# A change to a kernel

A Trainium2 kernel in raw Bass. Each change is traced through the code before it is run; then its result is given, and at the end why.

## The inputs

From the reference program:

~~~python
kernel_name = 'mk_seq_preln_d1_jaxref_r8_afb540'
_drawn_inputs = setup_inputs
def setup_inputs(seed: int=0):
    np.random.seed(seed)
    _w = jnp.asarray
    def _L0_attn_setup():
        import jax, jax.numpy as jnp
        import numpy as np
        DIM = 128
        HEADS = 16
        HEAD_DIM = 64
        key = jax.random.key(seed)
        ks = jax.random.split(key, 6)
        inner = HEADS * HEAD_DIM
        s = 0.02
        return {'x': jax.random.normal(ks[0], (2, 256, DIM), dtype=jnp.float32), 'Wq': jax.random.normal(ks[1], (DIM, inner), dtype=jnp.float32) * s, 'Wk': jax.random.normal(ks[2], (DIM, inner), dtype=jnp.float32) * s, 'Wv': jax.random.normal(ks[3], (DIM, inner), dtype=jnp.float32) * s, 'Wo': jax.random.normal(ks[4], (inner, DIM), dtype=jnp.float32) * s, 'bo': jax.random.normal(ks[5], (DIM,), dtype=jnp.float32) * s}
    _L0_attn_in = _L0_attn_setup()
    def _L0_ffn_setup():
        import jax, jax.numpy as jnp
        import numpy as np
        B, S, D_IN, D_OUT = (16, 512, 128, 128)
        ACT_BITS = 8
        QB = float(2 ** (ACT_BITS - 1) - 1)
        key = jax.random.key(seed)
        k1, k2, k3 = jax.random.split(key, 3)
        x = jax.random.normal(k1, (B, S, D_IN), dtype=jnp.float32)
        ternary_weight = jax.random.randint(k2, (D_OUT, D_IN), 0, 3, dtype=jnp.int32)
        bias = jax.random.normal(k3, (D_OUT,), dtype=jnp.float32)
        act_scale = (jnp.max(jnp.abs(x)) / QB).astype(jnp.float32)
        return {'x': x, 'ternary_weight': ternary_weight, 'bias': bias, 'act_scale': act_scale}
    _L0_ffn_in = _L0_ffn_setup()
    _d = {'L0_attn_x': _L0_attn_in['x'], 'L0_attn_Wq': _L0_attn_in['Wq'], 'L0_attn_Wk': _L0_attn_in['Wk'], 'L0_attn_Wv': _L0_attn_in['Wv'], 'L0_attn_Wo': _L0_attn_in['Wo'], 'L0_attn_bo': _L0_attn_in['bo'], 'L0_ffn_ternary_weight': _L0_ffn_in['ternary_weight'], 'L0_ffn_bias': _L0_ffn_in['bias'], 'L0_ffn_act_scale': _L0_ffn_in['act_scale']}
    _x0 = _d['L0_attn_x']
    _d['L0_attn_x'] = jax.random.normal(jax.random.fold_in(jax.random.key(seed), 1), (1, 2048, 128), dtype=_x0.dtype)
    del _x0
    return _d
def setup_inputs(seed=0):
    import zlib
    import numpy as np
    out = dict(_drawn_inputs(seed))
    spreads = {}
    factors = {'L0_attn_Wq': 8.0,
     'L0_attn_Wk': 8.0,
     'L0_attn_Wv': 4.546,
     'L0_attn_Wo': 4.562,
     'L0_attn_bo': 3.103}
    for name, (base, spread) in spreads.items():
        noise = np.random.default_rng([zlib.crc32(name.encode()), seed]).standard_normal(out[name].shape)
        drawn = base * np.exp(spread * noise) if base else spread * noise
        out[name] = jnp.asarray(drawn.astype(out[name].dtype))
    for name, factor in factors.items():
        out[name] = (out[name] * factor).astype(out[name].dtype)
    return out
~~~

## The kernel

This version passes the check below. Parts that the changes do not touch are left out, as marked.

~~~python
from contextlib import ExitStack
import numpy as np
import concourse.bass as bass
from concourse import mybir
F32 = mybir.dt.float32
F32R = mybir.dt.float32r
I32 = mybir.dt.int32
ALU = mybir.AluOpType
ACT = mybir.ActivationFunctionType
AX = mybir.AxisListType
P = 128
SEQ, DIM = 2048, 128
HEADS, HEAD = 16, 64
PAIRS = HEADS // 2
BLOCK = 512
BLOCKS = SEQ // BLOCK
TILES = SEQ // P
PER_BLOCK = BLOCK // P
UNITS = sum(PER_BLOCK * (b + 1) for b in range(BLOCKS))
ITEMS = 2 * UNITS
AHEAD = 44
RING = 5
FIRST = 8
SPLIT = 31
SHARED = {2, 3}
SMALLEST_N = 256
MASKED = -1e30
LOWEST = -3e38
SCALE = 1.0 / 8.0
EPS = 1e-5
QB = 127.0
ROUND = 1.5 * 2.0 ** 23
HI, LO = 0, 1
A, B = 0, 1
UNIT = [(b, j) for b in range(BLOCKS) for j in range(PER_BLOCK * (b + 1))]
ITEM = [(b, h, r, ch) for b in range(BLOCKS) for h in (A, B) for r in range(PER_BLOCK) for ch in range(b + 1)]
UNIT0 = [UNIT.index((b, 0)) for b in range(BLOCKS)]
ITEM_END = [max(k for k, it in enumerate(ITEM) if it[0] == b) + 1 for b in range(BLOCKS)]
FIRST_EVENTS = {
# ... lines 40 to 44 left out
}
EVENTS = {
    1: ("v", 0, 6), 2: ("sum", -1, 3), 4: ("out", -1, 3), 5: ("k", 1, 0), 6: ("sum", 0, 0), 8: ("shift", 0, 2),
    9: ("k", 1, 1), 10: ("v", 0, 7), 11: ("q", 1, 0), 12: ("out", 0, 0), 13: ("q", 1, 1), 14: ("sum", 0, 1),
    16: ("v", 1, 0), 17: ("k", 1, 2), 18: ("out", 0, 1), 19: ("shift", 0, 3), 20: ("v", 1, 1), 21: ("q", 1, 2),
    22: ("v", 1, 2), 24: ("v", 1, 3), 25: ("k", 1, 3), 26: ("sum", 0, 2), 28: ("v", 1, 4),
    29: ("q", 1, 3), 30: ("out", 0, 2), 31: ("shift", 1, 0), 32: ("shift", 1, 1), 33: ("v", 1, 5),
}
LAST_EVENTS = {
    27: ("qturn", 0, 0), 28: ("prod", 0, 0), 34: ("qturn", 0, 1), 36: ("prod", 0, 1), 46: ("qturn", 0, 2),
    48: ("prod", 0, 2), 49: ("qturn", 0, 3), 50: ("prod", 0, 3),
}
LAST_ROOTS = {18: (0,), 26: (1,), 34: (2,), 45: (3,)}
LAST_WORK = {
    16: ("measure", 0), 19: ("invert", 0), 21: ("measure", 1), 22: ("round", 0), 24: ("clip", 0), 27: ("invert", 1),
    29: ("round", 1), 31: ("clip", 1), 32: ("measure", 2), 35: ("invert", 2), 37: ("round", 2), 39: ("clip", 2),
    45: ("measure", 3), 46: ("invert", 3), 47: ("round", 3), 48: ("clip", 3),
}
LAST_HELP = {
    20: ("normalise", 0), 23: ("probe", 0), 28: ("normalise", 1), 30: ("probe", 1), 36: ("normalise", 2),
    38: ("probe", 2), 46: ("normalise", 3), 47: ("probe", 3),
}
PER_PAIR = {"k": BLOCKS, "q": BLOCKS, "v": TILES // 4, "shift": BLOCKS, "sum": BLOCKS, "out": BLOCKS,
            "qturn": 0, "prod": 0}
EVENT_KINDS = tuple(PER_PAIR)
BEFORE = [
    ("ln", 0), ("split", 0), ("stats", 1), ("turn", 0), ("stats", 2), ("k", 0), ("roots", 1), ("q", 0), ("v", 0),
    ("end", "k", 0), ("norm", 1), ("end", "q", 0), ("turn", 1), ("v", 1), ("k", 1), ("tw", 0), ("items", 0, 4),
    ("warm", 0), ("q", 1), ("items", 4, 8), ("end", "k", 1), ("turn", 2), ("shift", 0), ("end", "q", 1),
    ("turn", 3), ("k", 2), ("items", 8, 10), ("q", 2), ("items", 10, 12), ("end", "k", 2), ("unit", 0),
    ("items", 12, 14), ("v", 2), ("end", "q", 2), ("items", 14, 16), ("unit", 1), ("items", 16, 18), ("values", 0),
    ("items", 18, 20), ("v", 3), ("items", 20, 22), ("unit", 2), ("items", 22, 24), ("values", 1),
    ("items", 24, 26), ("shift", 1), ("unit", 3), ("items", 26, 28), ("k", 3), ("items", 28, 30), ("values", 2),
# ... lines 78 to 83 left out
EARLY_ITEMS = list(range(8))
FIRST_BANK = {("k", 0): "max_0", ("q", 0): "max_1", ("k", 1): "st_1b", ("q", 1): "o", ("q", 2): "o"}
BESIDE = [e for e in BEFORE if FIRST_BANK.get(e) == "o"]
POOL_HELPS = [e for e in BEFORE if e in [(kind, c) for kind in "kq" for c in range(2, BLOCKS)]]
class Pair:
    def __init__(self, index):
        self.index = index
    def __add__(self, n):
        return Pair(self.index + n)
    @property
    def parity(self):
        return self.index % 2
    @property
    def exists(self):
        return 0 <= self.index < PAIRS
    @property
    def is_first(self):
        return self.index == 0
    @property
    def is_last(self):
        return self.index == PAIRS - 1
    def count(self, per_pair, c):
        value = per_pair * self.index + c
        return value if value > 0 else None
def wait(eng, sem, value):
    if value is not None:
        eng.wait_ge(sem, value)
def at_step(pair, s):
    return (pair + 1, s - UNITS) if s >= UNITS else (pair, s)
def events_at(pair, s):
    now, u = at_step(pair, s)
    table = FIRST_EVENTS if now.is_first else EVENTS
    if u in table:
        kind, rel, arg = table[u]
        if (now + rel).exists and not (kind == "v" and (now + rel).parity):
            return [(kind, now + rel, arg)]
    if pair.is_last and s in LAST_EVENTS:
        kind, rel, arg = LAST_EVENTS[s]
        return [(kind, pair, arg)]
    return []
def items_at(pair, s):
    now, u = at_step(pair, s)
    found = []
    for k in (2 * u + AHEAD, 2 * u + AHEAD + 1):
        of, k = (now + 1, k - ITEMS) if k >= ITEMS else (now, k)
        if of.exists:
            found.append((of, k))
    return found
def first_column(b, j):
    return P * max(0, j - PER_BLOCK * b)
def build(nc, x, wq, wk, wv, wo, bo, tw, fbias, ascale, out):
    with ExitStack() as ctx:
        def sb(name, shape, dt=F32):
            return ctx.enter_context(nc.sbuf_tensor(name, shape, dt))
        def ps(name, shape):
            return ctx.enter_context(nc.psum_tensor(name, shape, F32))
        def sem(name):
            return ctx.enter_context(nc.semaphore(name))
        x_sb = sb("x_sb", [P, TILES, DIM])
# ... lines 143 to 146 left out
        wo_sb = [sb(f"wo_{i}", [P, DIM]) for i in range(2)]
# ... lines 148 to 152 left out
        probs = [sb(f"probs_{i}", [P, 2, BLOCK]) for i in range(RING)]
        acc = [sb(f"acc_{i}", [P, 2, BLOCK]) for i in range(2)]
# ... lines 155 to 158 left out
        o_raw = sb("o_raw", [P, BLOCK])
        o_norm = sb("o_norm", [P, BLOCK])
        rec = sb("rec", [P, BLOCK // 32])
        recip = sb("recip", [P, BLOCK])
        yT = sb("yT", [P, SEQ])
        ident = sb("ident", [P, P])
        mask_qk = sb("mask_qk", [P, P])
        ones = sb("ones", [P, HEAD])
# ... lines 167 to 178 left out
        st_ps = [ps(f"st_{i}", [P, 2, BLOCK]) for i in range(2)]
        max_ps = [ps(f"max_{i}", [P, BLOCK]) for i in range(2)]
        o_ps = ps("o_ps", [P, BLOCK])
        misc = ps("misc", [P, BLOCK])
# ... lines 183 to 206 left out
        filled = {k: sem(f"filled_{k}") for k in PER_PAIR}
        drained = {k: sem(f"drained_{k}") for k in PER_PAIR}
# ... lines 209 to 215 left out
        probs_done = sem("probs_done")
        diagonal_done = sem("diagonal_done")
        values_done = sem("values_done")
        acc_shared = sem("acc_shared")
        acc_pool = sem("acc_pool")
        o_copied = sem("o_copied")
# ... lines 222 to 230 left out
        ACC_POOL = [PER_BLOCK * (b + 1) - 1 for b in range(BLOCKS)]
        ACC_POOL0 = [sum(ACC_POOL[:b]) for b in range(BLOCKS)]
        ACC_POOL_PAIR = sum(ACC_POOL)
        QY_DMAS = 16 * 4
        def is_shared(pair, b):
            return b in SHARED or (pair.is_last and b == BLOCKS - 1)
        def shared_count(pair, b, n):
            blocks = [c for c in sorted(SHARED) if c < b]
            return pair.count(sum(ACC_POOL[c] for c in SHARED), sum(ACC_POOL[c] for c in blocks) + n)
        def acc_ready(eng, pair, b):
            if is_shared(pair, b):
                wait(eng, acc_shared, shared_count(pair, b, ACC_POOL[b]))
            wait(eng, acc_pool, pair.count(ACC_POOL_PAIR, ACC_POOL0[b] + ACC_POOL[b]))
        def wait_probs(eng, pair, u):
            b, j = UNIT[u]
            if j < PER_BLOCK * b:
                wait(eng, probs_done, pair.count(UNITS, u + 1))
            else:
                wait(eng, diagonal_done, pair.count(TILES, j + 1))
        def probs_summed(eng, pair, u):
            b, j = UNIT[u]
            if is_shared(pair, b):
                wait(eng, acc_shared, shared_count(pair, b, max(j, 1)))
            wait(eng, acc_pool, pair.count(ACC_POOL_PAIR, ACC_POOL0[b] + max(j, 1)))
        def normalise(eng, ts):
            for t in ts:
                ins = eng.tensor_scalar(xn[:, t, :], x_sb[:, t, :], mean_var[:, t, 0:1], inv[:, t:t + 1],
                                        ALU.subtract, ALU.mult)
            return ins
        def split_weights(eng, pair):
            wait(eng, wraw_in, pair.count(40, 40 if pair.parity else 48))
            wait(eng, filled["q"], pair.count(BLOCKS, 0))
            if not pair.parity:
                wait(eng, filled["v"], pair.count(TILES // 4, 0))
            n = slice(0, 2) if pair.parity else slice(0, 4)
            eng.tensor_copy(w_split[:, HI, n, :], w_raw[:, n, :]).then_inc(w_hi, 1)
            wait(eng, w_hi, pair.count(1, 1))
            eng.tensor_tensor(w_split[:, LO, n, :], w_raw[:, n, :], w_split[:, HI, n, :].bitcast(F32),
                              ALU.subtract).then_inc(w_done, 1)
        def lows(kind, pair, arg):
            at = slice(BLOCK * arg, BLOCK * (arg + 1))
            his = (kx if kind == "k" else qx)[pair.parity]
            to = ky[pair.parity] if kind == "k" else his
            a, b = (slice(0, HEAD), slice(HEAD, P)) if kind == "k" else (slice(HEAD, P), slice(0, HEAD))
            return ((to[A][a, at], his[A][0:HEAD, at].bitcast(F32), slice(0, HEAD)),
                    (to[B][b, at], his[B][HEAD:P, at].bitcast(F32), slice(HEAD, P)))
        def unit_before(pair, u, n):
            return (pair, u - n) if u >= n else (pair + -1, u - n + UNITS)
        def prev_event(pair, s):
            for t in range(s - 1, s - 1 - UNITS, -1):
                got = events_at(pair, t) if t >= 0 else events_at(pair + -1, t + UNITS)
                if got and got[0][0] not in ("qturn", "prod"):
                    return got[0]
        def before_prev(n):
            for e in reversed(BEFORE[:n]):
                if e[0] in EVENT_KINDS and FIRST_BANK.get(e) == FIRST_BANK.get(BEFORE[n]):
                    return e[0], Pair(0), e[1]
        def bank(kind, pair, arg):
            named = {"max_0": max_ps[0], "max_1": max_ps[1], "st_1b": st_ps[1][:, 1, :], "o": o_ps}
            return named[FIRST_BANK[kind, arg]] if pair.is_first and (kind, arg) in FIRST_BANK else misc
        def last_bank(kind, arg):
            if kind == "out":
                return o_ps if arg == BLOCKS - 1 else misc
            return max_ps[("qturn", "prod").index(kind)]
        def spare(e):
            n = POOL_HELPS.index(e)
            return yT[:, BLOCK * n:BLOCK * (n + 1)]
        def helped_tiles(b):
            return range(PER_BLOCK * b + (2 if b == BLOCKS - 1 else 0), PER_BLOCK * (b + 1))
        def item_bank(pair, k):
            if pair.is_first and k in EARLY_ITEMS:
                return (max_ps[0], max_ps[1], st_ps[0][:, 0, :], st_ps[0][:, 1, :])[k % 4], 4
            return max_ps[k % 2], 2
        def event_gone(pe, kind, pair, arg):
            if kind == "sum":
                wait(pe, o_scaled, pair.count(BLOCKS, arg + 1))
            elif pair.is_first and (kind, arg) in POOL_HELPS:
                pe.wait_ge(spare_full, POOL_HELPS.index((kind, arg)) + 1)
            else:
                wait(pe, drained[kind], pair.count(PER_PAIR[kind], arg + 1))
        block = ctx.enter_context(nc.Block())
        def all_steps(step):
            for n in range(PAIRS):
                for s in range(FIRST, FIRST + UNITS if n < PAIRS - 1 else max(LAST_EVENTS) + 2):
                    step(Pair(n), s)
        @block.sync
        def _(sp):
            def load_qkv(pair):
                for n, w in enumerate((wq, wk)):
                    sp.dma_start(w_raw[:, n, :], w.rearrange("k (n c) -> k n c", c=P)[:, pair.index, :]
                                 ).then_inc(wraw_in, 16)
                if not pair.parity:
                    sp.dma_start(w_raw[:, 2:4, :].rearrange("k n c -> k (n c)"),
                                 wv.rearrange("k (n c) -> k n c", c=2 * P)[:, pair.index // 2, :]).then_inc(wraw_in, 16)
            def move_v(pair):
                wait(sp, values_done, pair.count(UNITS, UNIT0[BLOCKS - 1] + 1))
                sp.dma_start(v_sb[1][:, :, :], xn[:, :, :]).then_inc(v_moved, 16)
            def load_wo(pair):
                sp.dma_start(wo_sb[pair.parity][:, :], wo.rearrange("(n p) d -> p n d", p=P)[:, pair.index, :]
                             ).then_inc(wo_in[pair.parity], 16)
            def double_k(pair, c):
                wait(sp, hi_done["k"], pair.count(2 * BLOCKS, 2 * c + 2))
                at = slice(BLOCK * c, BLOCK * (c + 1))
                ka, kb = kx[pair.parity]
                sp.dma_start(ka[HEAD:P, at].bitcast(F32), ka[0:HEAD, at].bitcast(F32)).then_inc(k_twice[c], 16)
                sp.dma_start(kb[0:HEAD, at].bitcast(F32), kb[HEAD:P, at].bitcast(F32)).then_inc(k_twice[c], 16)
# ... lines 337 to 392 left out
        def _(pe):
            def project(kind, pair, c):
                n = "qk".index(kind)
                at = slice(BLOCK * c, BLOCK * (c + 1))
                if c == 0:
                    wait(pe, w_done, pair.count(1, 1))
                to = bank(kind, pair, c)
                pe.matmul(to[:, :], w_split[:, HI, n, :], xT[HI][:, at], start=True, stop=False)
                pe.matmul(to[:, :], w_split[:, HI, n, :], xT[LO][:, at], start=False, stop=False)
                pe.matmul(to[:, :], w_split[:, LO, n, :], xT[HI][:, at], start=False, stop=True
                          ).then_inc(filled[kind], 1)
            def project_v(pair, n):
                if n == 0:
                    wait(pe, w_done, pair.count(1, 1))
                for half in range(2):
                    at = slice(P * (2 * n + half), P * (2 * n + half + 1))
                    to = misc[:, 2 * P * half:2 * P * (half + 1)]
                    w_hi2, w_lo2 = (w_split[:, part, 2:4, :].rearrange("p n c -> p (n c)") for part in (HI, LO))
                    pe.matmul(to, xT[HI][:, at], w_hi2, start=True, stop=False, skip_group_check=True)
                    pe.matmul(to, xT[HI][:, at], w_lo2, start=False, stop=False, skip_group_check=True)
                    mm = pe.matmul(to, xT[LO][:, at], w_hi2, start=False, stop=True, skip_group_check=True)
                mm.then_inc(filled["v"], 1)
            def event(kind, pair, arg, before):
                if kind in ("qturn", "prod"):
                    pe.wait_ge(max_taken, PAIRS * ITEMS)
                    wait(pe, drained[kind], arg or None)
                    if kind == "prod":
                        pe.wait_ge(drained["qturn"], arg + 1)
                elif before and not (kind == "out" and pair.is_last and arg == BLOCKS - 1):
                    event_gone(pe, *before)
                if kind in ("k", "q"):
                    project(kind, pair, arg)
                elif kind == "v":
                    project_v(pair, arg)
                elif kind == "shift":
                    wait(pe, row_max_done, pair.count(BLOCKS, arg + 1))
                    pe.transpose(misc[0:2 * PER_BLOCK, 0:P], row_max[arg % 2][:, :], ident[:, :]
                                 ).then_inc(filled["shift"], 1)
                elif kind == "sum":
                    acc_ready(pe, pair, arg)
                    pe.matmul(misc[0:HEAD, :], ones[:, :], acc[arg % 2][:, A, :], start=True, stop=True)
                    pe.matmul(misc[HEAD:P, :], ones[:, :], acc[arg % 2][:, B, :], start=True, stop=True
                              ).then_inc(filled["sum"], 1)
                elif kind == "out" and pair.is_last:
                    pe.wait_ge(drained["out"], BLOCKS * (PAIRS - 2) + arg + 1)
                    to = last_bank(kind, arg)
                    if arg == BLOCKS - 1:
                        pe.wait_ge(o_copied, BLOCKS * PAIRS)
                    for r in range(PER_BLOCK):
                        at = slice(P * r, P * (r + 1))
                        pe.matmul(to[:, at], yT[:, BLOCK * arg:BLOCK * (arg + 1)][:, at], ident[:, :],
                                  start=(r == 0), stop=False, skip_group_check=True)
                    pe.wait_ge(o_scaled, BLOCKS * (PAIRS - 1) + arg + 1)
                    if arg == 0:
                        wait(pe, wo_in[pair.parity], wo_loads(pair))
                    for r in range(PER_BLOCK):
                        at = slice(P * r, P * (r + 1))
                        mm = pe.matmul(to[:, at], o_norm[:, at], wo_sb[pair.parity][:, :], start=False, stop=True,
                                       skip_group_check=True)
                    mm.then_inc(filled["out"], 1)
                elif kind == "out":
                    wait(pe, o_scaled, pair.count(BLOCKS, arg + 1))
                    if arg == 0:
                        wait(pe, wo_in[pair.parity], wo_loads(pair))
                    pe.matmul(misc[:, :], wo_sb[pair.parity][:, :], o_norm[:, :], start=True, stop=True
                              ).then_inc(filled["out"], 1)
                elif kind == "qturn":
                    pe.wait_ge(quant_done, arg + 1)
                    for r in range(PER_BLOCK):
                        mm = pe.transpose(last_bank(kind, arg)[:, P * r:P * (r + 1)], quant[arg % 2][:, P * r:P * (r + 1)], ident[:, :])
                    mm.then_inc(filled[kind], 1)
                elif kind == "prod":
                    pe.wait_ge(twt_done, 1)
                    for r in range(PER_BLOCK):
                        mm = pe.matmul(last_bank(kind, arg)[:, P * r:P * (r + 1)], quantT[:, P * r:P * (r + 1)], twT[:, :],
                                       start=True, stop=True, skip_group_check=True)
                    mm.then_inc(filled[kind], 1)
            def wo_loads(pair):
                return 16 * (pair.index // 2 + 1)
            def item(pair, k):
                b, h, r, ch = ITEM[k]
                if h == A and r == 0 and ch == 0:
                    wait(pe, drained["q"], pair.count(BLOCKS, b + 1))
                    wait(pe, k_twice[b], pair.count(32, 32))
                to, ago = item_bank(pair, k)
# ... lines 478 to 482 left out
            def scores(pair, u):
                b, j = UNIT[u]
                if j == 0:
                    wait(pe, drained["k"], pair.count(BLOCKS, b + 1))
                    wait(pe, qy_in[b % 2], pair.count(2 * QY_DMAS, (b // 2 + 1) * QY_DMAS))
                of, v = unit_before(pair, u, 2)
# ... lines 489 to 491 left out
                for h in (A, B):
# ... lines 493 to 496 left out
                    mm = pe.matmul(to[:, c0:BLOCK], ky[pair.parity][h][:, keys], qy[b % 2][h][:, c0:BLOCK],
                                   start=False, stop=True, skip_group_check=True)
                mm.then_inc(scores_done, 1)
            def values(pair, u):
                b, j = UNIT[u]
                if j == 0:
                    if not pair.parity:
                        wait(pe, drained["v"], pair.count(TILES // 4, PER_BLOCK // 2 * (b + 1)))
                    elif b == 0:
                        wait(pe, v_moved, pair.count(8, 8))
                    wait(pe, o_copied, pair.count(BLOCKS, b))
                wait_probs(pe, pair, u)
                c0 = first_column(b, j)
                last = j == PER_BLOCK * (b + 1) - 1
                for h in (A, B):
                    mm = pe.matmul(o_ps[HEAD * h:HEAD * (h + 1), c0:BLOCK],
                                   v_sb[pair.parity][:, j, HEAD * h:HEAD * (h + 1)],
                                   probs[u % RING][:, h, c0:BLOCK], start=(j == 0), stop=last,
                                   skip_group_check=True)
                mm.then_inc(values_done, 1)
            pe.wait_ge(consts, 1)
            for n, e in enumerate(BEFORE):
                if e[0] == "turn":
                    c = e[1]
                    pe.wait_ge(xn_done, c + 1)
                    if c == 2:
                        pe.wait_ge(twt_done, 1)
                    elif c == 3:
                        pe.wait_ge(drained["k"], 2)
                    for r in range(PER_BLOCK):
                        mm = pe.transpose(st_ps[c // 2][:, c % 2, P * r:P * (r + 1)], xn[:, PER_BLOCK * c + r, :],
                                          ident[:, :])
                    mm.then_inc(xt_turned, 1)
                elif e[0] == "items":
                    pe.wait_ge(xlo_done, 2)
                    pe.wait_ge(drained["k"], 1)
                    for k in range(e[1], e[2]):
                        item(Pair(0), k)
# ... lines 535 to 551 left out
                elif e[0] == "tw":
                    pe.wait_ge(tw_done, 1)
                    pe.transpose(st_ps[1][:, 0, 0:P], tw_f[:, :], ident[:, :]).then_inc(twt_turned, 1)
            pe.wait_ge(consts, 4)
            def step(pair, s):
# ... lines 557 to 561 left out
                if now.exists:
                    scores(now, u)
                if not u % 2:
                    for of, k in found:
                        item(of, k)
                    for ago in (2, 1):
                        of, v = unit_before(now, u, ago)
                        if of.exists and (now.exists or u == 0):
                            values(of, v)
                for kind, of, arg in events_at(pair, s):
                    event(kind, of, arg, prev_event(pair, s))
            all_steps(step)
        @block.scalar
        def _(act):
            def event(kind, pair, arg):
                at = slice(BLOCK * arg, BLOCK * (arg + 1))
                if kind in ("k", "q"):
                    wait(act, filled[kind], pair.count(BLOCKS, arg + 1))
                    to = (kx if kind == "k" else qx)[pair.parity]
                    x = bank(kind, pair, arg)
                    act.copy(to[A][0:HEAD, at], x[0:HEAD, :]).then_inc(hi_done[kind], 1)
                    act.copy(to[B][HEAD:P, at], x[HEAD:P, :]).then_inc(hi_done[kind], 1)
                elif kind == "v":
                    wait(act, filled["v"], pair.count(TILES // 4, arg + 1))
                    tiles = slice(2 * arg, 2 * arg + 2)
                    both = misc.rearrange("p (t n c) -> p t n c", t=2, n=2)
                    act.copy(v_sb[0][:, tiles, :], both[:, :, 0, :])
                    wait(act, v_moved, pair.count(8, 0))
                    act.copy(xn[:, tiles, :], both[:, :, 1, :]).then_inc(drained["v"], 1)
                elif kind == "shift":
                    wait(act, qy_in[arg % 2], pair.count(2 * QY_DMAS, (arg // 2) * QY_DMAS))
                    wait(act, filled["shift"], pair.count(BLOCKS, arg + 1))
                    act.mul(shift[arg % 2][:, :], misc[0:2 * PER_BLOCK, 0:P], -1.0).then_inc(drained["shift"], 1)
                elif kind == "qturn":
                    act.wait_ge(filled["qturn"], arg + 1)
                    wait(act, filled["prod"], arg or None)
                    act.copy(quantT[:, :], last_bank(kind, arg)[:, :]).then_inc(drained["qturn"], 1)
            def take_root(ts, n):
                act.wait_ge(var_done, n)
                act.activation(root[:, ts], mean_var[:, ts, 1], ACT.Sqrt, bias=eps[:, :], scale=0.25
                               ).then_inc(root_done, 1)
            def help_normalise(b):
                act.wait_ge(inv_done, b + 1)
                for t in helped_tiles(b):
                    ins = act.activation(xn[:, t, :], x_sb[:, t, :], ACT.Identity, bias=drift[:, t:t + 1],
                                         scale=inv[:, t:t + 1])
                ins.then_inc(xn_helped, 1)
            def probe(b):
                act.wait_ge(round_done, b + 1)
                wait(act, quant_done, b or None)
                ts = slice(PER_BLOCK * b, PER_BLOCK * (b + 1))
                act.activation(unclipped[:, :], xn[:, ts, :].rearrange("p t d -> p (t d)"), ACT.Identity,
                               bias=unround[:, :], scale=scale_used[:, :]).then_inc(probe_done, 1)
# ... lines 615 to 624 left out
            def copy_out(pair, b):
                wait(act, values_done, pair.count(UNITS, UNIT0[b] + PER_BLOCK * (b + 1)))
                wait(act, o_scaled, pair.count(BLOCKS, b))
                act.copy(o_raw[:, :], o_ps[:, :]).then_inc(o_copied, 1)
            def unit(now, u):
                for b in range(BLOCKS):
                    of = now if b < BLOCKS - 1 else now + -1
                    if u == (UNIT0[b] + PER_BLOCK * (b + 1) + 1) % UNITS and of.exists:
                        copy_out(of, b)
                if now.exists:
                    exp(now, u)
# ... lines 636 to 673 left out
        def _(dve):
            def event(kind, pair, arg):
                at = slice(BLOCK * arg, BLOCK * (arg + 1))
                if kind in ("k", "q"):
                    for h, (to, hi, rows) in enumerate(lows(kind, pair, arg)):
                        wait(dve, hi_done[kind], pair.count(2 * BLOCKS, 2 * arg + h + 1))
                        ins = dve.tensor_tensor(to, bank(kind, pair, arg)[rows, :], hi, ALU.subtract)
                    ins.then_inc(drained[kind], 1)
                elif kind == "out":
                    wait(dve, filled["out"], pair.count(BLOCKS, arg + 1))
                    if pair.is_last:
                        add_attention(arg)
                    elif pair.index == PAIRS - 2:
                        dve.scalar_tensor_tensor(out=yT[:, at], in0=misc[:, :], scalar=bo_sb, in1=yT[:, at],
                                                 op0=ALU.add, op1=ALU.add).then_inc(drained["out"], 1)
                    else:
                        dve.tensor_tensor(yT[:, at], misc[:, :], yT[:, at], ALU.add).then_inc(drained["out"], 1)
                elif kind == "prod":
                    ts = slice(PER_BLOCK * arg, PER_BLOCK * (arg + 1))
                    dve.wait_ge(filled["prod"], arg + 1)
                    dve.tensor_tensor(xn[:, ts, :], last_bank(kind, arg).rearrange("p (t d) -> p t d", d=DIM), x_sb[:, ts, :],
                                      ALU.add).then_inc(drained["prod"], 1)
            def turn_sums(pair, b):
                wait(dve, filled["sum"], pair.count(BLOCKS, b + 1))
                dve.transpose(recip[:, :], misc[:, :]).then_inc(drained["sum"], 1)
            def invert_sums(pair, b):
                wait(dve, drained["sum"], pair.count(BLOCKS, b + 1))
                dve.reciprocal(rec[:, :], recip[:, 0:BLOCK:32]).then_inc(rec_done, 1)
            def spread_sums(pair, b):
                wait(dve, rec_done, pair.count(BLOCKS, b + 1))
                dve.transpose(misc[:, :], rec[:, :].rearrange("p (s o) -> p s o", o=1).to_broadcast(
                    (P, BLOCK // 32, 32))).then_inc(spread_done, 1)
            def divide(pair, b):
                wait(dve, spread_done, pair.count(BLOCKS, b + 1))
                wait(dve, o_copied, pair.count(BLOCKS, b + 1))
                wait(dve, filled["out"], pair.count(BLOCKS, b))
                dve.tensor_tensor(o_norm[:, :], o_raw[:, :], misc[:, :], ALU.mult).then_inc(o_scaled, 1)
            def item(pair, k):
                b, h, r, ch = ITEM[k]
# ... lines 713 to 723 left out
                                             in1=mask_qk[:, :], scale=1.0, scalar=LOWEST, op0=ALU.add, op1=ALU.max,
                                             accum_out=part_max[:, b, row, b + 1:b + 2]).then_inc(max_taken, 1)
                if k + 1 == ITEM_END[b]:
                    wait(dve, max_taken, pair.count(ITEMS, k + 1))
                    wait(dve, filled["shift"], pair.count(BLOCKS, b - 1))
                    dve.tensor_reduce(row_max[b % 2][:, :], part_max[:, b, :, 0:b + 2], AX.X, ALU.max
                                      ).then_inc(row_max_done, 1)
            def add_up_shared(pair, u):
                b, j = UNIT[u]
                if j == 0:
                    return
                c0 = first_column(b, j)
                to = acc[b % 2][:, B, :]
                wait_probs(dve, pair, u)
                if j == 1:
                    wait(dve, filled["sum"], pair.count(BLOCKS, b - 1))
                    dve.tensor_tensor(to, probs[(u - 1) % RING][:, B, :], probs[u % RING][:, B, :],
                                      ALU.add).then_inc(acc_shared, 1)
                else:
                    wait(dve, acc_shared, shared_count(pair, b, j - 1))
                    dve.tensor_tensor(to[:, c0:BLOCK], to[:, c0:BLOCK], probs[u % RING][:, B, c0:BLOCK],
                                      ALU.add).then_inc(acc_shared, 1)
            def unit(now, u):
                of, v = unit_before(now, u, 1)
                if of.exists and is_shared(of, UNIT[v][0]):
                    add_up_shared(of, v)
            steps = [0]
            def link(ins):
                steps[0] += 1
                ins.then_inc(chain, 1)
                dve.wait_ge(chain, steps[0])
            def add_stats(ts):
                for t in ts:
                    ins = dve.bn_stats(stats[:, t, :], x_sb[:, t, :])
                link(ins)
            def aggregate(ts):
                for t in ts:
                    ins = dve.bn_aggr(mean_var[:, t, :], stats[:, t, :])
                ins.then_inc(var_done, 1)
            def measure(ts):
                add_stats(ts)
                aggregate(ts)
# ... lines 766 to 774 left out
            def block_tiles(b):
                return range(PER_BLOCK * b, PER_BLOCK * (b + 1))
            def add_attention(b):
                ts = block_tiles(b)
                x2 = x_sb[:, ts.start:ts.stop, :]
                dve.tensor_tensor(x2, last_bank("out", b).rearrange("p (t d) -> p t d", d=DIM), x2, ALU.add
                                  ).then_inc(drained["out"], 1)
            def measure_again(b):
                dve.wait_ge(drained["out"], BLOCKS * (PAIRS - 1) + b + 1)
                measure(block_tiles(b))
                if b == BLOCKS - 1:
                    clear_quant(b)
            def invert_again(b):
                for n, bs in enumerate(bs for t, bs in sorted(LAST_ROOTS.items())):
                    if bs[0] == b:
                        ts = slice(PER_BLOCK * b, PER_BLOCK * (bs[-1] + 1))
                        invert_roots(range(ts.start, ts.stop), 2 + n + 1)
                        dve.scalar_tensor_tensor(out=drift[:, ts], in0=mean_var[:, ts, 0], scalar=-1.0,
                                                 in1=inv[:, ts], op0=ALU.mult, op1=ALU.mult
                                                 ).then_inc(inv_done, len(bs))
            def clear_quant(b):
                if b >= 2:
                    dve.wait_ge(filled["qturn"], b - 1)
                dve.wait_ge(w_done, PAIRS)
                dve.memset(quant[b % 2][:, :], 0.0)
            def round_off(b):
                ts = block_tiles(b)
                own = [t for t in ts if t not in helped_tiles(b)]
                def added(ts):
                    x = xn[:, ts[0]:ts[-1] + 1, :].rearrange("p t d -> p (t d)")
                    return dve.tensor_scalar(x, x, per_scale[:, :], ROUND, ALU.mult, ALU.add)
                if own:
                    link(normalise(dve, own))
                    added(own)
                else:
                    clear_quant(b)
                dve.wait_ge(xn_helped, b + 1)
                added(helped_tiles(b)).then_inc(round_done, 1)
                dve.wait_ge(round_done, b + 1)
            def clip(b):
                ts = block_tiles(b)
                xq = xn[:, ts.start:ts.stop, :].rearrange("p t d -> p (t d)")
                link(dve.tensor_scalar(clipped[:, :], xq, ROUND, QB, ALU.subtract, ALU.min))
                link(dve.tensor_scalar(clipped[:, :], clipped[:, :], -QB, scale_used[:, :], ALU.max, ALU.mult))
                link(dve.tensor_scalar(clipped[:, :], clipped[:, :], 1e4, -1e4, ALU.min, ALU.max))
                number = unclipped[:, :].bitcast(I32)
                dve.wait_ge(probe_done, b + 1)
                link(dve.tensor_tensor(number, unclipped[:, :], unclipped[:, :], ALU.is_equal))
                dve.copy_predicated(quant[b % 2][:, :], number, clipped[:, :]).then_inc(quant_done, 1)
                x2 = x_sb[:, ts.start:ts.stop, :]
                bias = fbias_sb[:, :].rearrange("p (o d) -> p o d", o=1).to_broadcast((P, PER_BLOCK, DIM))
                link(dve.tensor_tensor(x2, x2, bias, ALU.add))
            dve.memset(eps[:, :], EPS / 4)
            dve.memset(ones[:, :], 1.0)
            link(dve.memset(part_max[:, :, :, :], LOWEST))
            dve.memset(warm[:, :], 0.0).then_inc(dconsts, 1)
            for e in BEFORE:
                if e[0] == "ln" and e[1] == 0:
                    dve.wait_ge(x_in[0], 16)
# ... lines 834 to 891 left out
                    work, b = LAST_WORK.get(s, (None, None))
                    if work == "measure":
                        measure_again(b)
                    elif work == "invert":
                        invert_again(b)
                    elif work == "round":
                        round_off(b)
                    elif work == "clip":
                        clip(b)
            all_steps(step)
        @block.gpsimd
        def _(pool):
            did = [0]
            def link(ins):
                did[0] += 1
                ins.then_inc(pool_chain, 1)
                pool.wait_ge(pool_chain, did[0])
            link(pool.memset(ident[:, :], 0.0))
            pool.affine_select(out=ident[:, :], in_=ident[:, :], compare_op=ALU.not_equal, fill=1.0, base=0,
# ... lines 911 to 916 left out
            def constant_rows(i):
                link(pool.memset(qy[i][A][HEAD:P, :].bitcast(F32), 0.0))
                link(pool.memset(qy[i][B][0:HEAD, :].bitcast(F32), 0.0))
                link(pool.memset(ky[i][A][HEAD:P, :].bitcast(F32), 1.0))
                pool.memset(ky[i][B][0:HEAD, :].bitcast(F32), 1.0).then_inc(consts, 1)
            pool.wait_ge(w_done, 1)
            constant_rows(0)
# ... lines 924 to 926 left out
            link(pool.tensor_copy(tw_f[:, :], tw_i[:, :]))
            pool.tensor_scalar(tw_f[:, :], tw_f[:, :], -1.0, None, ALU.add).then_inc(tw_done, 1)
            pool.wait_ge(tw_done, 1)
            for c in range(2, BLOCKS):
# ... lines 931 to 936 left out
            def mask_diagonal(pair, u):
                b, j = UNIT[u]
                if j < PER_BLOCK * b:
                    return
                tile = probs[u % RING][:, :, first_column(b, j):first_column(b, j) + P]
                wait(pool, probs_done, pair.count(UNITS, u + 1))
                wait(pool, diagonal_done, pair.count(TILES, j))
                pool.affine_select(out=tile, in_=tile, compare_op=ALU.is_ge, fill=0.0, base=0,
                                   pattern=[[0, 2], [1, P]], channel_multiplier=-1).then_inc(diagonal_done, 1)
            def add_up(pair, u):
                b, j = UNIT[u]
                if j == 0:
                    return
                c0 = first_column(b, j)
                n = ACC_POOL0[b] + j
                wait_probs(pool, pair, u)
                heads = slice(A, B) if is_shared(pair, b) else slice(A, B + 1)
                to = acc[b % 2][:, heads, :]
                if j == 1:
                    wait(pool, filled["sum"], pair.count(BLOCKS, b - 1))
                    if c0:
                        pool.tensor_tensor(to[:, :, 0:c0], probs[(u - 1) % RING][:, heads, 0:c0],
                                           ones[:, 0:1].rearrange("p (h n) -> p h n", h=1).to_broadcast((P, 2, c0)),
                                           ALU.mult)
                    pool.tensor_tensor(to[:, :, c0:BLOCK], probs[(u - 1) % RING][:, heads, c0:BLOCK],
                                       probs[u % RING][:, heads, c0:BLOCK], ALU.add).then_inc(acc_pool, 1)
                else:
                    wait(pool, acc_pool, pair.count(ACC_POOL_PAIR, n - 1))
                    pool.tensor_tensor(to[:, :, c0:BLOCK], to[:, :, c0:BLOCK], probs[u % RING][:, heads, c0:BLOCK],
                                       ALU.add).then_inc(acc_pool, 1)
            for n, e in enumerate(BEFORE):
                if e[0] == "unit":
# ... lines 969 to 987 left out
            def step(pair, s):
                now, u = at_step(pair, s)
                if now.exists:
                    mask_diagonal(now, u)
                    add_up(now, u)
                if u == SPLIT and (now + 2).exists:
                    split_weights(pool, now + 2)
            all_steps(step)
_INS = ["L0_attn_x", "L0_attn_Wq", "L0_attn_Wk", "L0_attn_Wv", "L0_attn_Wo", "L0_attn_bo",
        "L0_ffn_ternary_weight", "L0_ffn_bias", "L0_ffn_act_scale"]
def kernel(**inputs):
# ... lines 999 to 1002 left out
    for name in _INS:
# ... lines 1004 to 1007 left out
        args.append(nc.dram_tensor(f"in_{name}", a.shape, mybir.dt.from_np(a.dtype), kind="ExternalInput").ap())
    args.append(nc.dram_tensor("out", (1, SEQ, DIM), F32, kind="ExternalOutput").ap())
# ... lines 1010 to 1012 left out
~~~

## The check

Each version is built for the chip and then run in the instruction-level simulator with its race detector on. The run must end, and the outputs must be finite and agree with the reference within bounds. A version can fail by a data race, a semaphore race, a deadlock, NaN or inf, wrong values, a read of memory that it has not written, or a refusal by the build. The simulator fills memory that was never written with NaN and refuses most reads of bytes that still belong to an earlier tile. The race detector takes semaphore waits and drains, with what follows from them, as order. Queue order serves between TensorE's matmuls and transposes, except in the row-tile case below; on another engine it does not order a compute instruction's write after an earlier compute instruction's read, whatever the distance. It also counts as data races, when nothing orders them, two engines on one PSUM bank and 32-partition quadrant, reads included; two matmuls from different row tiles of one tiling mode into one bank and quadrant; and two Pool instructions in which different Q7 cores both read or both write the same 16 partitions, the cores being counted from each operand's start partition. A wait on an engine's compute instruction covers its earlier compute instructions. Most reads of SBUF or PSUM bytes last written under another tensor's name are refused, padding included.

## Change 1, to the kernel above

~~~diff
--- before.py
+++ after.py
@@ -51,21 +51,24 @@
     29: ("q", 1, 3), 30: ("out", 0, 2), 31: ("shift", 1, 0), 32: ("shift", 1, 1), 33: ("v", 1, 5),
 }
 LAST_EVENTS = {
-    27: ("qturn", 0, 0), 28: ("prod", 0, 0), 34: ("qturn", 0, 1), 36: ("prod", 0, 1), 46: ("qturn", 0, 2),
-    48: ("prod", 0, 2), 49: ("qturn", 0, 3), 50: ("prod", 0, 3),
+    27: ("qturn", 0, 0), 28: ("prod", 0, 0), 34: ("qturn", 0, 1), 36: ("prod", 0, 1),
+    38: ("xturn", 0, 3), 41: ("heads", 0, 3), 42: ("qturn", 0, 2), 43: ("prod", 0, 2), 49: ("qturn", 0, 3),
+    50: ("prod", 0, 3),
 }
+LAST_ADDED = PER_BLOCK * BLOCKS - 3
 LAST_ROOTS = {18: (0,), 26: (1,), 34: (2,), 45: (3,)}
 LAST_WORK = {
     16: ("measure", 0), 19: ("invert", 0), 21: ("measure", 1), 22: ("round", 0), 24: ("clip", 0), 27: ("invert", 1),
     29: ("round", 1), 31: ("clip", 1), 32: ("measure", 2), 35: ("invert", 2), 37: ("round", 2), 39: ("clip", 2),
-    45: ("measure", 3), 46: ("invert", 3), 47: ("round", 3), 48: ("clip", 3),
+    43: ("measure", 3), 45: ("bias", 2), 46: ("invert", 3), 47: ("round", 3), 48: ("clip", 3),
 }
 LAST_HELP = {
     20: ("normalise", 0), 23: ("probe", 0), 28: ("normalise", 1), 30: ("probe", 1), 36: ("normalise", 2),
     38: ("probe", 2), 46: ("normalise", 3), 47: ("probe", 3),
 }
 PER_PAIR = {"k": BLOCKS, "q": BLOCKS, "v": TILES // 4, "shift": BLOCKS, "sum": BLOCKS, "out": BLOCKS,
-            "qturn": 0, "prod": 0}
+            "qturn": 0, "prod": 0, "xturn": 0, "sums": 0, "heads": 0}
+AT_THE_END = ("qturn", "prod", "heads")
 EVENT_KINDS = tuple(PER_PAIR)
 BEFORE = [
     ("ln", 0), ("split", 0), ("stats", 1), ("turn", 0), ("stats", 2), ("k", 0), ("roots", 1), ("q", 0), ("v", 0),
@@ -115,7 +118,10 @@
     table = FIRST_EVENTS if now.is_first else EVENTS
     if u in table:
         kind, rel, arg = table[u]
-        if (now + rel).exists and not (kind == "v" and (now + rel).parity):
+        of = now + rel
+        if of.is_last and arg == BLOCKS - 1 and kind in ("sum", "out"):
+            return []
+        if of.exists and not (kind == "v" and of.parity):
             return [(kind, now + rel, arg)]
     if pair.is_last and s in LAST_EVENTS:
         kind, rel, arg = LAST_EVENTS[s]
@@ -241,6 +247,15 @@
             if is_shared(pair, b):
                 wait(eng, acc_shared, shared_count(pair, b, ACC_POOL[b]))
             wait(eng, acc_pool, pair.count(ACC_POOL_PAIR, ACC_POOL0[b] + ACC_POOL[b]))
+        def head_banks():
+            return ((st_ps[1][:, 0, :], A, (0, 1)), (st_ps[1][:, 1, :], B, (0, 1)), (st_ps[0][:, 1, :], A, (2, 3)),
+                    (o_ps, B, (2, 3)))
+        def added_up(pair, u):
+            b, j = UNIT[u]
+            return j > 0 and not (pair.is_last and b == BLOCKS - 1 and j > LAST_ADDED)
+        def acc_ready_to(eng, pair, j):
+            wait(eng, acc_shared, shared_count(pair, BLOCKS - 1, j))
+            wait(eng, acc_pool, pair.count(ACC_POOL_PAIR, ACC_POOL0[BLOCKS - 1] + j))
         def wait_probs(eng, pair, u):
             b, j = UNIT[u]
             if j < PER_BLOCK * b:
@@ -279,7 +294,7 @@
         def prev_event(pair, s):
             for t in range(s - 1, s - 1 - UNITS, -1):
                 got = events_at(pair, t) if t >= 0 else events_at(pair + -1, t + UNITS)
-                if got and got[0][0] not in ("qturn", "prod"):
+                if got and got[0][0] not in AT_THE_END:
                     return got[0]
         def before_prev(n):
             for e in reversed(BEFORE[:n]):
@@ -290,7 +305,7 @@
             return named[FIRST_BANK[kind, arg]] if pair.is_first and (kind, arg) in FIRST_BANK else misc
         def last_bank(kind, arg):
             if kind == "out":
-                return o_ps if arg == BLOCKS - 1 else misc
+                return misc
             return max_ps[("qturn", "prod").index(kind)]
         def spare(e):
             n = POOL_HELPS.index(e)
@@ -413,12 +428,23 @@
                     mm = pe.matmul(to, xT[LO][:, at], w_hi2, start=False, stop=True, skip_group_check=True)
                 mm.then_inc(filled["v"], 1)
             def event(kind, pair, arg, before):
+                if kind == "heads":
+                    pe.wait_ge(o_copied, BLOCKS * PAIRS)
+                    pe.wait_ge(probs_done, UNITS * PAIRS)
+                    for to, h, rs in head_banks():
+                        rows = slice(HEAD * h, HEAD * (h + 1))
+                        for r in rs:
+                            at = slice(P * r, P * (r + 1))
+                            mm = pe.matmul(to[:, at], o_raw[rows, at], wo_sb[pair.parity][rows, :], start=True,
+                                           stop=True, skip_group_check=True)
+                        mm.then_inc(filled["heads"], 1)
+                    return
                 if kind in ("qturn", "prod"):
                     pe.wait_ge(max_taken, PAIRS * ITEMS)
                     wait(pe, drained[kind], arg or None)
                     if kind == "prod":
                         pe.wait_ge(drained["qturn"], arg + 1)
-                elif before and not (kind == "out" and pair.is_last and arg == BLOCKS - 1):
+                elif before:
                     event_gone(pe, *before)
                 if kind in ("k", "q"):
                     project(kind, pair, arg)
@@ -436,8 +462,6 @@
                 elif kind == "out" and pair.is_last:
                     pe.wait_ge(drained["out"], BLOCKS * (PAIRS - 2) + arg + 1)
                     to = last_bank(kind, arg)
-                    if arg == BLOCKS - 1:
-                        pe.wait_ge(o_copied, BLOCKS * PAIRS)
                     for r in range(PER_BLOCK):
                         at = slice(P * r, P * (r + 1))
                         pe.matmul(to[:, at], yT[:, BLOCK * arg:BLOCK * (arg + 1)][:, at], ident[:, :],
@@ -456,6 +480,12 @@
                         wait(pe, wo_in[pair.parity], wo_loads(pair))
                     pe.matmul(misc[:, :], wo_sb[pair.parity][:, :], o_norm[:, :], start=True, stop=True
                               ).then_inc(filled["out"], 1)
+                elif kind == "xturn":
+                    pe.wait_ge(drained["out"], BLOCKS * (PAIRS - 1))
+                    for r in range(PER_BLOCK):
+                        at = slice(P * r, P * (r + 1))
+                        mm = pe.transpose(misc[:, at], yT[:, BLOCK * arg:BLOCK * (arg + 1)][:, at], ident[:, :])
+                    mm.then_inc(filled["xturn"], 1)
                 elif kind == "qturn":
                     pe.wait_ge(quant_done, arg + 1)
                     for r in range(PER_BLOCK):
@@ -514,6 +544,25 @@
                                    probs[u % RING][:, h, c0:BLOCK], start=(j == 0), stop=last,
                                    skip_group_check=True)
                 mm.then_inc(values_done, 1)
+            def end_sums(pair, part):
+                first, b = UNIT0[BLOCKS - 1], BLOCKS - 1
+                if part == 0:
+                    acc_ready_to(pe, pair, LAST_ADDED)
+                    pe.wait_ge(probs_done, UNITS * PAIRS - 1)
+                    for r in range(PER_BLOCK):
+                        for h in (A, B):
+                            pe.matmul(st_ps[0][:, 0, PER_BLOCK * h + r:PER_BLOCK * h + r + 1],
+                                      acc[b % 2][:, h, P * r:P * (r + 1)], ones[:, 0:1], start=(r == 0 and h == A),
+                                      stop=False, skip_group_check=True)
+                j = LAST_ADDED + 1 + part
+                wait_probs(pe, pair, first + j)
+                for r in range(j - PER_BLOCK * b, PER_BLOCK):
+                    for h in (A, B):
+                        mm = pe.matmul(st_ps[0][:, 0, PER_BLOCK * h + r:PER_BLOCK * h + r + 1],
+                                       probs[(first + j) % RING][:, h, P * r:P * (r + 1)], ones[:, 0:1], start=False,
+                                       stop=(part == 1), skip_group_check=True)
+                if part == 1:
+                    mm.then_inc(filled["sums"], 1)
             pe.wait_ge(consts, 1)
             for n, e in enumerate(BEFORE):
                 if e[0] == "turn":
@@ -568,6 +617,8 @@
                         of, v = unit_before(now, u, ago)
                         if of.exists and (now.exists or u == 0):
                             values(of, v)
+                            if of.is_last and v >= UNITS - 2:
+                                end_sums(of, v - (UNITS - 2))
                 for kind, of, arg in events_at(pair, s):
                     event(kind, of, arg, prev_event(pair, s))
             all_steps(step)
@@ -688,6 +739,25 @@
                                                  op0=ALU.add, op1=ALU.add).then_inc(drained["out"], 1)
                     else:
                         dve.tensor_tensor(yT[:, at], misc[:, :], yT[:, at], ALU.add).then_inc(drained["out"], 1)
+                elif kind == "xturn":
+                    ts = slice(PER_BLOCK * arg, PER_BLOCK * (arg + 1))
+                    dve.wait_ge(filled["xturn"], 1)
+                    dve.tensor_tensor(x_sb[:, ts, :], misc.rearrange("p (t d) -> p t d", d=DIM), x_sb[:, ts, :], ALU.add
+                                      ).then_inc(drained["xturn"], 1)
+                elif kind == "heads":
+                    dve.wait_ge(filled["sums"], 1)
+                    link(dve.reciprocal(rec[:, 0:2 * PER_BLOCK], st_ps[0][:, 0, 0:2 * PER_BLOCK]))
+                    dve.wait_ge(drained["xturn"], 1)
+                    for n, (bank_of, h, rs) in enumerate(head_banks()):
+                        dve.wait_ge(filled["heads"], n + 1)
+                        for r in rs:
+                            x_t = x_sb[:, PER_BLOCK * arg + r, :]
+                            ins = dve.scalar_tensor_tensor(out=x_t, in0=bank_of[:, P * r:P * (r + 1)],
+                                                           scalar=rec[:, PER_BLOCK * h + r:PER_BLOCK * h + r + 1],
+                                                           in1=x_t, op0=ALU.mult, op1=ALU.add)
+                        if n < 3:
+                            link(ins)
+                    ins.then_inc(drained["out"], 1)
                 elif kind == "prod":
                     ts = slice(PER_BLOCK * arg, PER_BLOCK * (arg + 1))
                     dve.wait_ge(filled["prod"], arg + 1)
@@ -730,7 +800,7 @@
                                       ).then_inc(row_max_done, 1)
             def add_up_shared(pair, u):
                 b, j = UNIT[u]
-                if j == 0:
+                if not added_up(pair, u):
                     return
                 c0 = first_column(b, j)
                 to = acc[b % 2][:, B, :]
@@ -821,6 +891,10 @@
                 dve.wait_ge(probe_done, b + 1)
                 link(dve.tensor_tensor(number, unclipped[:, :], unclipped[:, :], ALU.is_equal))
                 dve.copy_predicated(quant[b % 2][:, :], number, clipped[:, :]).then_inc(quant_done, 1)
+                if b != BLOCKS - 2:
+                    add_bias(b)
+            def add_bias(b):
+                ts = block_tiles(b)
                 x2 = x_sb[:, ts.start:ts.stop, :]
                 bias = fbias_sb[:, :].rearrange("p (o d) -> p o d", o=1).to_broadcast((P, PER_BLOCK, DIM))
                 link(dve.tensor_tensor(x2, x2, bias, ALU.add))
@@ -898,6 +972,8 @@
                         round_off(b)
                     elif work == "clip":
                         clip(b)
+                    elif work == "bias":
+                        add_bias(b)
             all_steps(step)
         @block.gpsimd
         def _(pool):
@@ -945,7 +1021,7 @@
                                    pattern=[[0, 2], [1, P]], channel_multiplier=-1).then_inc(diagonal_done, 1)
             def add_up(pair, u):
                 b, j = UNIT[u]
-                if j == 0:
+                if not added_up(pair, u):
                     return
                 c0 = first_column(b, j)
                 n = ACC_POOL0[b] + j
~~~

### Trace

1. The diff, in order.
 - `LAST_EVENTS`: adds `38: ("xturn", 0, 3)` and `41: ("heads", 0, 3)`; moves qturn 2 from step 46 to 42 and prod 2 from 48 to 43. `LAST_ADDED` = 13.
 - `LAST_WORK`: measure 3 moves to 43, and a bias 2 is added at 45. `PER_PAIR` gains xturn, sums and heads, so `filled` and `drained` semaphores exist for them.
 - `events_at`: a new early `return []` for the last pair's sum 3 and out 3.
 - Helpers `head_banks`, `added_up`, `acc_ready_to`; `prev_event` skips `AT_THE_END`; `last_bank("out")` is always misc.
 - PE: heads matmuls into st_ps[1] (both halves), st_ps[0][:, 1] and o_ps; xturn into misc; `end_sums` into st_ps[0][:, 0].
 - DVE: xturn and heads events on x_sb tiles 12..15 and rec; `add_up_shared` is cut short; `add_bias` is split out of `clip`.
 - Pool: `add_up` is cut short.

2. Step numbering. UNITS = 4 + 8 + 12 + 16 = 40. For Pair(7), `all_steps` runs s from 8 to max(LAST_EVENTS) + 1 = 51. For s >= 40, `at_step` gives (Pair(8), s - 40). UNIT0[3] = 24, so (3, 14) is unit 38 and (3, 15) is unit 39.

3. `end_sums`. At s = 40, u = 0, `values` runs for units 38 and 39 and `end_sums` follows each. Part 0 waits for acc up to j = 13 and for `probs_done` of 319, which covers exp of unit 38. Unit j = 14 starts at column 256, so r runs over 2, 3; j = 15 gives r = 3. Ring slots are 38 % 5 = 3 and 39 % 5 = 4. Does the first `start` wipe other columns' sums? It is issued once, at r = 0 and h = A, and clears the bank's bits. Each later column then overwrites on its first write and adds afterwards, which is the one-`first_mm` idiom in the Trainium skill's page "PSUM — Partial Sum Buffer". The diagonal wait inside `wait_probs` covers the masked tiles.

4. The `added_up` cut. For j = 14, 15 of the last block neither Pool nor DVE adds, and `acc_ready_to` asks for exactly j = 13 counts on both semaphores. No later pair needs the missing counts. This closes.

5. xturn at s = 38. Index 38 is not in `EVENTS`, so `LAST_EVENTS` is reached. `prev_event` walks back past prod and qturn to ("out", Pair 7, 2) at 30, and `event_gone` waits `drained["out"]` for 31. misc is free, and the wait for 28 covers the yT adds. DVE waits `filled["xturn"]` before reading misc.

6. heads at s = 41. Here u = 1 and `EVENTS[1]` is ("v", 0, 6) with of = Pair(8), which does not exist, so the code falls through to `LAST_EVENTS[41]`. PE waits `o_copied` for 32: `copy_out(Pair(7), 3)` is called at u = (24 + 16 + 1) % 40 = 1, and it waits `o_scaled` for 31, which is met by the divides of blocks 0 to 2. The wait for `probs_done` of 320 frees both st_ps tensors. The A matmuls use rows 0:64 and the B matmuls rows 64:128, in separate banks, so two row tiles never meet in one bank. DVE reads each bank only after its own `filled["heads"]` count, and rec lies in SBUF behind a link. This closes.

7. qturn 2 at s = 42. Does the new early return affect it? `at_step(Pair(7), 42)` = (Pair(8), 2). The table is `EVENTS`, with `2: ("sum", -1, 3)`. Then of = Pair(8) + -1 = Pair(7), which is last; arg = 3 = BLOCKS - 1 and the kind is sum. The test `if of.is_last and arg == BLOCKS - 1 and kind in ("sum", "out")` holds, and the body is `return []`. The lookup `if pair.is_last and s in LAST_EVENTS` stands below it and is never reached, so ("qturn", 0, 2) is never produced. No other step yields it, since key 42 is its only entry.

8. The next event. At s = 43, u = 3 is not in `EVENTS`, so `LAST_EVENTS[43]` gives ("prod", Pair 7, 2). On PE: `pe.wait_ge(max_taken, PAIRS * ITEMS)`, `drained["prod"]` of 2, then `pe.wait_ge(drained["qturn"], arg + 1)`, that is 3.

9. Who raises `drained["qturn"]`? Only ACT's qturn event, once per event: steps 27 and 34 give 2. The third event produced is qturn 3 at s = 49. On PE it stands behind the blocked prod 2, and it is the only remaining source of `filled["qturn"]`. ACT's event first waits `filled["qturn"]` for arg + 1, so even an ACT copy issued for block 2 from lines left out would wait for 3 while PE has signalled only 2. PE therefore never passes the wait. ACT's step is partly left out, but no ordering there can supply the missing transpose on PE.

10. The other early return, at s = 44: `EVENTS[4]` is ("out", -1, 3), also suppressed, but `LAST_EVENTS` has no 44. At 49 and 50, u = 9 and 10 name Pair(8), which does not exist, or a v for it, so they fall through. Only step 42 collides. The old table put qturn 2 at 46, where `EVENTS[6]` belongs to Pair(8) and falls through.

11. DVE after this. measure 3 waits `drained["out"]` for 28 + 3 + 1 = 32, which heads supplies. `add_bias(2)` at 45 comes before prod 2 in program order. `clear_quant(3)` waits `filled["qturn"]` for 2, which is met. DVE then blocks at prod 2 or later, and the final stores cannot follow.

12. Weighing. The added banks, sums and transposes close on their waits, so no race is found before the end. The lost qturn is fixed in the instruction stream and holds on every schedule: PE waits for a third `drained["qturn"]` that nothing can raise. The forecast is a deadlock in the last pair's tail.

Verdict before the run: it deadlocks (chance of passing: 3 in 100).

### Result

The version deadlocked.

~~~text
DeadlockException: Deadlock detected!
simulate(): machine quiescent with 9 timeline(s) still parked — deadlock:
  Core 0: DVE waits for PE, PE waits for ACT, ACT waits for DVE.
  Core 0: DVE is stuck at I-10857 (TensorTensor, kernel.py:764): filled_prod (Sem135) is 2 and must be >= 3. PE I-5466 (Matmult, kernel.py:497) would add 1, but comes 4 instructions after I-5462, where PE is stuck; 1 more instruction would add to it.
  Core 0: PE is stuck at I-5462 (EventSemaphore, just before kernel.py:497): drained_qturn (Sem145) is 2 and must be >= 3. ACT I-7539 (TensorCopy, kernel.py:649) would add 1, but comes 5 instructions after I-7532, where ACT is stuck.
  Core 0: ACT is stuck at I-7532 (Activation, kernel.py:657): inv_done (Sem124) is 3 and must be >= 4. DVE I-10869 (TensorScalarPtr, kernel.py:862) would add 1, but comes 7 instructions after I-10857, where DVE is stuck.
  Core 0: PL is stuck at I-12267 (EventSemaphore, just after kernel.py:1020): barrier_Pool_Activation_PE_DVE_SP_gather (Sem96) is 0 and must be >= 4. ACT I-12258 (Drain, just after kernel.py:649) would add 1, but comes 7 instructions after I-7532, where ACT is stuck; 3 more instructions would add to it.
  Core 0: SP is stuck at I-421 (DMACopy, kernel.py:391): drained_prod (Sem146) is 2 and must be >= 3. DVE I-10857 (TensorTe
~~~

## Trying a fix

Steps 7 to 9 found it: key 42's lost qturn leaves drained_qturn at 2, needing 3. The lookup must fall through. Step 11's bias order fails too: inv_done comes 7 DVE instructions after prod, so measure 3 precedes prod and bias, keyed 45, likely follows; it must precede.

~~~diff
--- before.py
+++ after.py
@@ -61,5 +61,5 @@
     16: ("measure", 0), 19: ("invert", 0), 21: ("measure", 1), 22: ("round", 0), 24: ("clip", 0), 27: ("invert", 1),
     29: ("round", 1), 31: ("clip", 1), 32: ("measure", 2), 35: ("invert", 2), 37: ("round", 2), 39: ("clip", 2),
-    43: ("measure", 3), 45: ("bias", 2), 46: ("invert", 3), 47: ("round", 3), 48: ("clip", 3),
+    42: ("bias", 2), 43: ("measure", 3), 46: ("invert", 3), 47: ("round", 3), 48: ("clip", 3),
 }
 LAST_HELP = {
@@ -120,7 +120,6 @@
         kind, rel, arg = table[u]
         of = now + rel
-        if of.is_last and arg == BLOCKS - 1 and kind in ("sum", "out"):
-            return []
-        if of.exists and not (kind == "v" and of.parity):
+        dropped = of.is_last and arg == BLOCKS - 1 and kind in ("sum", "out")
+        if of.exists and not dropped and not (kind == "v" and of.parity):
             return [(kind, now + rel, arg)]
     if pair.is_last and s in LAST_EVENTS:
~~~

Falling through restores qturn 2 while the last pair's sum 3 and out 3 stay dropped. Bias 2 at 42 follows the last normalise of tiles 8 to 11 and, through its link, precedes the prod that reads them. Every wait count stays as it was. The remaining risk is a left-out DVE or ACT step order, or a race in the tail that the deadlock hid; both look smaller than the faults mended. Chance of passing: 84 in 100.

The patched version passed the check.

The run confirms the two hunks together; the patched version was not run on a chip. The fall-through cures the lost event and keeps the change's moves, except that bias 2 leaves 45 for 42, beside block 3's additions. The bias hunk was not tested alone, and its reading of the DVE order is partly a guess at left-out lines, as the tries say with "likely". By the tables, moving prod 2 behind key 45 would keep that order too.

## Why change 1 failed

A wait whose increment sits behind the waiter never ends; that follows from the code and the message. Before the change `events_at` had no early return, and qturn 2 stood at 46, where `EVENTS[6]` names Pair(8) and falls through. The same instruction streams on a chip would hang as well.

The second rule is a data order read from the code, which no run showed alone: prod 2 reads `x_sb` of its tiles, so the bias has to be added there first. Before the change `clip` added it at 39, ahead of prod 2 at 48.

The trace in hindsight. The forecast was right, and step 7 decided it: the early return hides key 42. Step 9 adds why PE can never pass its wait. Step 10 is false in its reason: "u = 9 and 10 name Pair(8), which does not exist, or a v for it". The table has `9: ("k", 1, 1)` and `10: ("v", 0, 7)`; with now = Pair(8) these name Pair(9) and Pair(8), neither of which exists. The conclusion that both steps fall through stands. Step 11 is also false where it says that `add_bias(2)` at 45 comes before prod 2: the tables list prod 2 at 43 and bias 2 at 45, and the message's distance of 7 instructions leaves no room for measure 3 between prod 2 and `inv_done`, though it does not show where the bias stands. By the tables prod 2 would have read `x_sb` without its bias, a fault that the deadlock would have hidden. Step 9 mentions left-out lines of ACT but does not rest on them.

To carry over. When an early return is added to a lookup that falls through to a second table, run every key of the second table through the first, with the wrapped index, and check that each event still reaches its engine. When an addition is split out and given its own key, check that it still precedes the event that reads its result.
